# A change to a kernel

A Trainium2 kernel in Tile. Each change is traced through the code before it is run; then its result is given, and at the end why.

## The inputs

From the reference program:

~~~python
kernel_name = 'mk_recurrent_d2_jaxref_r8_4ca49e'
~~~

The reference program's inputs, by name, type and shape:

~~~text
L0_attn_x: float32 [2, 1024, 256]
L0_attn_W_Q: float32 [256, 256]
L0_attn_W_K: float32 [128, 256]
L0_attn_W_V: float32 [128, 256]
L0_attn_W_O: float32 [256, 256]
L0_ffn_lut: float32 [16]
L0_ffn_gate_idx: int32 [688, 256]
L0_ffn_up_idx: int32 [688, 256]
L0_ffn_down_idx: int32 [256, 688]
L1_attn_Wx: float32 [256, 256]
L1_attn_Ww: float32 [256, 256]
L1_attn_bw: float32 [256]
L1_attn_Wk: float32 [256, 256]
L1_attn_Wv: float32 [256, 256]
L1_attn_Wr: float32 [256, 256]
L1_attn_Wout: float32 [256, 256]
L1_attn_gamma: float32 [256]
L1_attn_beta: float32 [256]
L1_ffn_gate_w: float32 [8, 256]
L1_ffn_expert_gate: float32 [8, 176, 256]
L1_ffn_expert_up: float32 [8, 176, 256]
L1_ffn_expert_down: float32 [8, 256, 176]
L1_ffn_shared_gate: float32 [352, 256]
L1_ffn_shared_up: float32 [352, 256]
L1_ffn_shared_down: float32 [256, 352]
~~~

## The kernel

This version passes the check below. Parts that the changes do not touch are left out, as marked.

~~~python
import math
from contextlib import ExitStack
import numpy as np
import concourse.bass as bass
import concourse.tile as tile
from concourse import mybir
from concourse.bass import ts
from concourse._compat import with_exitstack
F32 = mybir.dt.float32
I32 = mybir.dt.int32
AF = mybir.ActivationFunctionType
ALU = mybir.AluOpType
AX = mybir.AxisListType
P = 128
B = 2
S = 1024
NT = B * S
NTC = NT // P
CPB = S // P
E = 256
KC = E // P
NBLK = NT // 512
BC = 512 // P
EPS = 1e-5
HD = 16
KV = 8
SLOT = 32
NQT = 4
HS = 24
INTER = 688
LUT = 16
F0 = [(i * P, min(P, INTER - i * P)) for i in range((INTER + P - 1) // P)]
NF0 = len(F0)
WLUT = 2 * KC * INTER + NF0 * E
NLEV = 7
HALF = P // 2
NH = 64
NE = 8
EI = 176
EH = EI // 2
SH_CH = 2 * EI
FS = [(i * P, min(P, SH_CH - i * P)) for i in range((SH_CH + P - 1) // P)]
NFS = len(FS)
NTILE = (2 * NT + NE * (P - 1)) // P
C_ID = 0
C_BEF = P
C_COL = 2 * P
C_TOK = 3 * P
# ... lines 49 to 61 stand in the diff
        wqkv = att.tile([P, KC, 512], F32, name="wqkv")
        nc.scalar.dma_start(wqkv, wqkv_d)
        rope = att.tile([P, 2, CPB, 8], F32, name="rope")
        nc.scalar.dma_start(rope, rope_d)
        lut = att.tile([P, LUT], F32, name="lut")
# ... lines 67 to 107 stand in the diff
            t = b * CPB + c
            ps = bank(f"xnTp_{t}")
            for kc in range(KC):
                for k in range(2):
                    nc.tensor.transpose(
                        ps[:, (2 * kc + k) * P : (2 * kc + k + 1) * P], xns[t + k][:, ts(kc, P)], ident
                    )
            nc.scalar.copy(
                xnT[:, :, t * P : (t + 2) * P], ps.rearrange("p (k s) -> p k s", k=KC)
            )
        def qkv(b, c):
            t = b * CPB + c
            ps = bank(f"qkv_{t}")
            for kc in range(KC):
                nc.tensor.matmul(
# ... lines 123 to 130 stand in the diff
                    qk,
                    rope[:, which, c : c + 1, :].to_broadcast([P, 2 * HS, 8]),
# ... lines 133 to 139 stand in the diff
                (kn, slice(2 * KV, HS)),
                (qns[b][:, :, c], slice(0, 2 * KV)),
            ):
                def heads(a):
                    return a if dst is kn else a.rearrange("p (t i) d -> p t i d", i=4)
                nc.gpsimd.tensor_tensor(
                    dst[..., 0:8], heads(cs[:, 0, hs, :]), heads(sn[:, 1, hs, :]), ALU.subtract
                )
                nc.gpsimd.tensor_tensor(
                    dst[..., 8:16], heads(cs[:, 1, hs, :]), heads(sn[:, 0, hs, :]), ALU.add
                )
        def turn_k(b, c):
            pk = bank(f"kTp_{b}_{c}")
            pkv = pk.rearrange("p (j k s) -> p j k s", j=2, k=2)
            for j in range(2):
                for k in range(2):
                    nc.tensor.transpose(
                        pkv[:, j, k, :], knat[(c + k) % 4][:, ts(j, 4), :], ident
                    )
            nc.scalar.copy(
                kTs[b][:, :, c * P : (c + 2) * P], pk.rearrange("p (j s) -> p j s", j=2)
            )
        LSTEP = WLUT // 8
        codes = {}
        def decode(piece, j):
            at = slice(piece * LSTEP, (piece + 1) * LSTEP)
            if j == 0:
                codes[piece] = att2.tile([P, LSTEP], I32, tag="idx", name=f"idx_{piece}")
# ... lines 168 to 175 stand in the diff
                nc.gpsimd.tensor_tensor(wlut[:, at], wlut[:, at], dst, ALU.add)
        GROUPS = B * NQT
        UNITS = 16 * GROUPS
        qTs, tops, es, cxs, cts, ctxs = {}, {}, {}, {}, {}, {}
        def turn_q(g, h, tag):
            b, T = divmod(g, NQT)
            ps = bank(f"{tag}p_{g}_{h}")
            for c in range(BC):
                nc.tensor.transpose(ps[:, ts(c, P)], qns[b][:, T, BC * h + c], ident)
# ... lines 185 to 216 stand in the diff
            h, c = divmod(u, 8)
            at = slice(SLOT * i, SLOT * (i + 1))
            ps = bank(f"sc_{n}_{i}")
# ... lines 220 to 245 stand in the diff
        def divide(g, h):
            b, T = divmod(g, NQT)
            if b not in ctxs:
                ctxs[b] = att.tile([P, CPB, E], F32, tag="ctx", name=f"ctx_{b}")
            ps = bank(f"ctp_{g}_{h}")
            ct = cts.pop((g, h))
            for c in range(BC):
                nc.tensor.transpose(ps[:, ts(c, P)], ct[:, ts(c, P)], ident)
            psv = ps.rearrange("p (c i d) -> p c i d", c=BC, i=4)
            rd = att2.tile([P, BC, 4, 1], F32, tag="rd", name=f"rd_{g}_{h}")
            nc.vector.reciprocal(rd, psv[:, :, :, HD : HD + 1])
            nc.vector.tensor_tensor(
                ctxs[b][:, ts(h, BC), ts(T, 4 * HD)].rearrange("p c (i d) -> p c i d", i=4),
                psv[:, :, :, 0:HD],
                rd.to_broadcast([P, BC, 4, HD]),
                ALU.mult,
            )
        def project(b, c):
            t = b * CPB + c
            ps = bank(f"cTp_{t}")
            for kc in range(KC):
                nc.tensor.transpose(ps[:, ts(kc, P)], ctxs[b][:, c, ts(kc, P)], ident)
            cT = att2.tile([P, KC, P], F32, tag="cT", name=f"cT_{t}")
            nc.scalar.copy(cT, ps[:, 0:E].rearrange("p (k s) -> p k s", k=KC))
            po = bank(f"so_{t}")
            for kc in range(KC):
                nc.tensor.matmul(
# ... lines 273 to 291 stand in the diff
                lambda c=c: (norm(1, c), norm(1, c + 1)),
# ... lines 293 to 356 stand in the diff
    tc: tile.TileContext,
    x_d,
    wqkv_d,
    wo_d,
    rope_d,
    lut_d,
    idx_d,
    w1_d,
    gb_d,
    bw_d,
    gate_d,
    wgu_d,
    wd_d,
    wgs_d,
    wds_d,
    cst_d,
    msk_d,
    out_d,
):
    nc = tc.nc
    ctx.enter_context(tc.manual_schedule())
    pers = ctx.enter_context(tc.tile_pool(name="pers", bufs=1))
    small = ctx.enter_context(tc.tile_pool(name="small", bufs=2))
    hbm = ctx.enter_context(tc.tile_pool(name="hbm", bufs=1, space=bass.MemoryType.DRAM))
    def bank2(name):
        return big.tile([P, 2, 512], F32, tag="big", name=name)
    def bank1(name):
        return acc.tile([P, 512], F32, tag="acc", name=name)
    xs = pers.tile([P, NTC, E], F32, name="xs")
    x_v = x_d.rearrange("(c p) e -> p c e", p=P)
    for n in range(NBLK):
        nc.sync.dma_start(xs[:, ts(n, BC), :], x_v[:, ts(n, BC), :])
    cst = pers.tile([P, C_ALL], F32, name="cst")
    nc.gpsimd.dma_start(cst, cst_d)
    ident = cst[:, C_ID : C_ID + P]
    before = cst[:, C_BEF : C_BEF + P]
    cols = cst[:, C_COL : C_COL + P]
    tokid = cst[:, C_TOK : C_TOK + NTC]
    firsts = cst[:, C_TIL : C_TIL + NTILE + 1]
    prio = cst[:, C_PRIO : C_PRIO + NE]
    epst = pers.tile([P, 1], F32, name="epst")
    nc.vector.memset(epst, EPS)
    xnT = pers.tile([P, KC, NT], F32, name="xnT")
    s_sb = pers.tile([P, NTC, E], F32, name="s_sb")
    xn_h = hbm.tile([NT, E], F32, name="xn_h")
    y_h = hbm.tile([NTILE * P, E], F32, name="y_h")
    def normalize(out, src, mean, rstd):
        nc.vector.tensor_scalar(out, src, mean, rstd, ALU.subtract, ALU.mult)
    def transpose_block(srcs, name):
        ps = bank2(name)
        for kc in range(KC):
            for k, s in enumerate(srcs):
                nc.tensor.transpose(ps[:, kc, ts(k, P)], s[:, ts(kc, P)], ident)
        return ps
    def merge(*streams):
        order = sorted(
            ((k + 0.5) / len(st), i, k) for i, st in enumerate(streams) for k in range(len(st))
# ... lines 414 to 429 stand in the diff
    nc.sync.dma_start(wgs, wgs_d)
    wds = moe.tile([P, NFS, E], F32, name="wds")
    nc.sync.dma_start(wds, wds_d)
    wgu = moe.tile([P, KC, NE * 2 * EI], F32, name="wgu")
    nc.sync.dma_start(wgu, wgu_d)
    wd = moe.tile([EH, 2, NE * E], F32, name="wd")
    nc.sync.dma_start(wd, wd_d)
    gb = moe.tile([P, 2, KC], F32, name="gb")
    nc.sync.dma_start(gb, gb_d)
    w1 = moe.tile([P, KC, 6, E], F32, name="w1")
    nc.sync.dma_start(w1, w1_d)
    bw = moe.tile([P, KC], F32, name="bw")
    nc.sync.dma_start(bw, bw_d)
# ... lines 443 to 467 stand in the diff
        for f, (lo, sz) in enumerate(F0):
            nc.tensor.matmul(
                po[:, 0:E],
                hT0[n][:sz, f, ts(k, P)],
                wd0[:sz, f, :],
                start=(f == 0),
                stop=(f == NF0 - 1),
            )
        g = ff0.tile([P, E], F32, tag="g", name=f"g0_{t}")
        nc.scalar.activation(g, po[:, 0:E], AF.Silu)
        sgt = ff0.tile([P, E], F32, tag="sgt", name=f"sgt0_{t}")
        nc.gpsimd.tensor_tensor(sgt, s_sb[:, t, :], g, ALU.mult)
        nc.gpsimd.tensor_tensor(xs[:, t, :], xs[:, t, :], sgt, ALU.add)
    def stats(rows, name):
        mv = small.tile([P, BC, 2], F32, tag="mv", name=f"mv_{name}")
        for k, src in enumerate(rows):
            st = small.tile([P, 6], F32, tag="bst", name=f"bst_{name}_{k}", bufs=4)
            nc.vector.bn_stats(st, src)
            nc.vector.bn_aggr(mv[:, k, :], st)
        sd = small.tile([P, BC], F32, tag="sd", name=f"sd_{name}")
        nc.scalar.activation(sd, mv[:, :, 1], AF.Sqrt, bias=epst)
        rstd = small.tile([P, BC], F32, tag="rstd", name=f"rstd_{name}")
        nc.vector.reciprocal(rstd, sd)
        return mv, sd, rstd
    def norm1(n):
        mv, sd, rstd = stats([xs[:, n * BC + k, :] for k in range(BC)], f"b{n}")
        rows = []
        for k in range(BC):
            t = n * BC + k
            xn = small.tile([P, E], F32, tag="xn", name=f"xn1_{t}", bufs=4)
            normalize(xn, xs[:, t, :], mv[:, k, 0:1], rstd[:, k : k + 1])
            nc.sync.dma_start(xn_h[ts(t, P), :], xn)
            rows.append(xn)
        xrows[n] = rows
        mv2, _, rstd2 = stats(rows, f"c{n}")
        mean = moe.tile([P, BC], F32, name=f"mean2_{n}")
        nc.vector.tensor_tensor(mean, mv2[:, :, 0], sd, ALU.mult)
        nc.vector.tensor_tensor(mean, mean, mv[:, :, 0], ALU.add)
        scale = moe.tile([P, BC], F32, name=f"scale2_{n}")
        nc.vector.tensor_tensor(scale, rstd, rstd2, ALU.mult)
        means2[n], scales2[n] = mean, scale
    def turn1(n):
        ps = transpose_block(xrows.pop(n), f"x1Tp_{n}")
        nc.scalar.copy(xnT[:, :, ts(n, 512)], ps)
    def logits(n):
        ps = bank1(f"logits_{n}")
        psv = ps[:, 0 : BC * NE].rearrange("p (t e) -> p t e", e=NE)
        for k in range(BC):
            for kc in range(KC):
                nc.tensor.matmul(
                    psv[:, k, :],
                    xnT[:, kc, ts(n * BC + k, P)],
                    gate[:, kc, :],
                    start=(kc == 0),
# ... lines 522 to 543 stand in the diff
    rec2 = ctx.enter_context(tc.tile_pool(name="rec2", bufs=2))
    keep = ctx.enter_context(tc.tile_pool(name="keep", bufs=1))
    shp = ctx.enter_context(tc.tile_pool(name="shp", bufs=1))
    hS = {}
    def total(t):
        n, k = divmod(t, BC)
        lo = n * 512 + k % 2 * E
        return xnT[:, k // 2, lo : lo + E]
    def gate_up_s(n, f):
        if f == 0:
            hS[n] = shp.tile([P, NFS, 512], F32, tag="hS", name=f"hS_{n}")
        lo, sz = FS[f]
        ps = bank2(f"gus_{n}_{f}")
        for which in range(2):
            for kc in range(KC):
                nc.tensor.matmul(
                    ps[:sz, which, :],
                    wgs[:, kc, which * SH_CH + lo : which * SH_CH + lo + sz],
                    xnT[:, kc, ts(n, 512)],
                    start=(kc == 0),
                    stop=(kc == KC - 1),
                )
        sg = shp.tile([P, 512], F32, tag="sgs", name=f"sgs_{n}_{f}")
        nc.scalar.activation(sg[:sz], ps[:sz, 0, :], AF.Silu)
        nc.vector.tensor_tensor(hS[n][:sz, f, :], sg[:sz], ps[:sz, 1, :], ALU.mult)
    def down_s(n, k):
        po = bank1(f"ds_{n}_{k}")
        for k2 in range(2):
            for f, (lo, sz) in enumerate(FS):
                nc.tensor.matmul(
                    po[:, ts(k2, E)],
                    hS[n][:sz, f, ts(k + k2, P)],
                    wds[:sz, f, :],
                    start=(f == 0),
                    stop=(f == NFS - 1),
                )
        nc.scalar.copy(xnT[:, k // 2, ts(n, 512)], po)
    def shared(n):
        return [lambda f=f: gate_up_s(n, f) for f in range(NFS)] + [
            lambda k=k: down_s(n, k) for k in range(0, BC, 2)
        ]
    rtp = ctx.enter_context(ExitStack())
    rt_pool = rtp.enter_context(tc.tile_pool(name="route", bufs=1))
    rt_two = rtp.enter_context(tc.tile_pool(name="route2", bufs=2))
    RS = [P, NTC, NE]
# ... lines 589 to 592 left out
    wts = keep.tile([P, 2, NTC], F32, name="wts")
    places = keep.tile([P, NTC, 2], I32, name="places")
# ... lines 595 to 597 left out
    mx, sm, pr = rt("mx", [P, NTC]), rt("sm", [P, NTC]), rt("pr")
    eq, left = rt("eq"), rt("left")
    tops = [rt(f"top{k}", [P, NTC]) for k in range(2)]
    hots = [rt(f"hot{k}") for k in range(2)]
    both, all1 = rt("both"), rt("all1", [P, P])
    pad0, pad1 = rt("pad0", [P, 8 + NTC, NE]), rt("pad1", [P, 8 + NTC, NE])
    begun = rt("begun", [P, NE, NTC])
    ends = [rt(f"ends{k}", [P, 4 + NE]) for k in range(2)]
    nt, base = rt("nt", [P, NE]), rt("base")
    pos, slot = rt("pos", [P, NTC, 2]), rt("slot", [P, NTC, 2])
    past, owner = rt("past", [P, 2 * NTC, NTILE + 1]), rt("owner", [P, NTILE, NE])
    inside, from_ = rt("inside", [P, 2 * NTC, NTILE]), rt("from", [P, NTILE])
    def route_probs():
# ... lines 611 to 615 left out
        nc.vector.tensor_reduce(mx, pl, AX.X, ALU.max)
        nc.vector.tensor_tensor(pl, pl, wide(mx), ALU.subtract)
        nc.scalar.activation(pl, pl, AF.Exp)
        nc.vector.tensor_reduce(sm, pl, AX.X, ALU.add)
        nc.vector.reciprocal(sm, sm)
        nc.vector.tensor_tensor(pr, pl, wide(sm), ALU.mult)
    def route_top(k):
        src = left if k else pr
        first = rt(f"first{k}", [P, NTC])
        nc.vector.tensor_reduce(tops[k], src, AX.X, ALU.max)
        nc.vector.tensor_tensor(eq, src, wide(tops[k]), ALU.is_equal)
        nc.vector.tensor_tensor(eq, eq, prow, ALU.mult)
        nc.vector.tensor_reduce(first, eq, AX.X, ALU.max)
        nc.vector.tensor_tensor(hots[k], eq, wide(first), ALU.is_equal)
        if k == 0:
            nc.vector.scalar_tensor_tensor(left, hots[k], -2.0, pr, ALU.mult, ALU.add)
        else:
            nc.vector.tensor_tensor(both, hots[0], hots[1], ALU.add)
    def route_weights():
        den = rt("den", [P, NTC])
        nc.vector.tensor_tensor(den, tops[0], tops[1], ALU.add)
        nc.vector.tensor_scalar(den, den, 1e-20, None, ALU.add)
        nc.vector.reciprocal(den, den)
        for k in range(2):
            nc.vector.tensor_tensor(wts[:, k, :], tops[k], den, ALU.mult)
    def route_rank():
        flat = both.rearrange("p c e -> p (c e)")
        ps = bank1("rank")
# ... lines 644 to 647 left out
        src, dst = pad0, pad1
        for step in (1, 2, 4, 8):
            nc.vector.tensor_tensor(
                dst[:, 8:, :], src[:, 8:, :], src[:, 8 - step : 8 + NTC - step, :], ALU.add
            )
            src, dst = dst, src
        nc.vector.tensor_tensor(
            begun,
            src[:, 8 + NTC - 1, :].unsqueeze(2).to_broadcast([P, NE, NTC]),
            firsts[:, 0:NTC].unsqueeze(1).to_broadcast([P, NE, NTC]),
            ALU.is_gt,
        )
        nc.vector.tensor_reduce(nt, begun, AX.X, ALU.add)
        nc.vector.tensor_scalar(ends[0][:, 4:], nt, float(P), None, ALU.mult)
        e0, e1 = ends
        for step in (1, 2, 4):
            nc.vector.tensor_tensor(
                e1[:, 4:], e0[:, 4:], e0[:, 4 - step : 4 + NE - step], ALU.add
            )
            e0, e1 = e1, e0
        nc.vector.tensor_tensor(base, src[:, 7 : 7 + NTC, :], psv[:, 0], ALU.add)
# ... lines 669 to 671 left out
        for k in range(2):
            nc.vector.tensor_tensor(eq, hots[k], base, ALU.mult)
            nc.vector.tensor_reduce(pos[:, :, k], eq, AX.X, ALU.add)
# ... lines 675 to 681 left out
        nc.vector.tensor_reduce(from_, owner, AX.X, ALU.add)
        nc.vector.tensor_scalar(what, from_, float(NE - 1), None, ALU.min)
    def route_tiles():
        flat = pos.rearrange("p c k -> p (c k)")
        shape = [P, 2 * NTC, NTILE + 1]
# ... lines 687 to 692 left out
        nc.vector.tensor_reduce(slot.rearrange("p c k -> p (c k)"), past, AX.X, ALU.add)
        nc.vector.tensor_scalar(slot, slot, -1.0, -float(P), ALU.add, ALU.mult)
        nc.vector.tensor_tensor(slot, slot, pos, ALU.add)
        nc.vector.tensor_tensor(
            inside, past[:, :, 0:NTILE], past[:, :, 1 : NTILE + 1], ALU.subtract
        )
        nc.vector.tensor_tensor(
            inside.rearrange("p (c k) t -> p c (k t)", k=2),
            inside.rearrange("p (c k) t -> p c (k t)", k=2),
            tokid.unsqueeze(2).to_broadcast([P, NTC, 2 * NTILE]),
            ALU.mult,
        )
    whop = []
    def route_ids(c):
        if c == 0:
            whop.append(bank1("who"))
        at = rt_two.tile([P, 2, P], F32, tag="at", name=f"at_{c}", bufs=3)
# ... lines 710 to 715 left out
        for k in range(2):
            nc.tensor.matmul(
# ... lines 718 to 721 left out
                stop=(c == NTC - 1 and k == 1),
            )
        if c == NTC - 1:
            nc.vector.tensor_copy(who, whop[0][:, 0:NTILE])
    tiles = {}
    YB = 4
    def fetch(i):
        xg = mt.tile([P, E], F32, tag="xg", name=f"xg_{i}", bufs=3)
        nc.gpsimd.indirect_dma_start(
# ... lines 731 to 733 left out
            in_offset=bass.IndirectOffsetOnAxis(ap=who[:, i : i + 1], axis=0),
        )
        tiles["x", i] = xg
    def turn_x(i):
        ps = bank1(f"xgT_{i}")
        xg = tiles.pop(("x", i))
        for kc in range(KC):
            nc.tensor.transpose(ps[:, ts(kc, P)], xg[:, ts(kc, P)], ident)
        xT = mt.tile([P, KC, P], F32, tag="xT", name=f"xT_{i}")
        nc.scalar.copy(xT, ps[:, 0:E].rearrange("p (k s) -> p k s", k=KC))
        tiles["xT", i] = xT
    def gate_up(i):
        e = nc.tensor.value_load(what[0:1, i : i + 1], min_val=0, max_val=NE - 1)
        tiles["e", i] = e
        ps = bank1(f"gue_{i}")
        xT = tiles.pop(("xT", i))
        for kc in range(KC):
            nc.tensor.matmul(
                ps[:, 0 : 2 * EI],
                xT[:, kc, :],
                wgu[:, kc, bass.ds(e * (2 * EI), 2 * EI)],
# ... lines 755 to 757 left out
        sg = mt.tile([P, EI], F32, tag="sge", name=f"sge_{i}")
        nc.scalar.activation(sg, ps[:, 0:EI], AF.Silu)
        nc.vector.tensor_tensor(sg, sg, ps[:, EI : 2 * EI], ALU.mult)
        tiles["h", i] = sg
    def turn_h(i):
        ps = bank1(f"hgT_{i}")
        h = tiles.pop(("h", i))
        for k in range(2):
            nc.tensor.transpose(ps[:EH, ts(k, P)], h[:, ts(k, EH)], ident)
        hT = mt.tile([EH, 2, P], F32, tag="hTe", name=f"hTe_{i}")
        nc.vector.tensor_copy(hT, ps[:EH, 0 : 2 * P].rearrange("p (k s) -> p k s", k=2))
        tiles["hT", i] = hT
    def down(i):
        ps = bank1(f"dne_{i}")
        e, hT = tiles.pop(("e", i)), tiles.pop(("hT", i))
        for k in range(2):
            nc.tensor.matmul(
                ps[:, 0:E],
                hT[:, k, :],
                wd[:, k, bass.ds(e * E, E)],
# ... lines 778 to 780 left out
        y = mt.tile([P, E], F32, tag="ye", name=f"ye_{i}", bufs=3)
        nc.scalar.copy(y, ps[:, 0:E])
        nc.sync.dma_start(y_h[ts(i, P), :], y)
    def experts():
        steps = []
        for i in range(NTILE + 3):
            for what_, lag in ((fetch, -2), (turn_x, 0), (turn_h, 2), (gate_up, 1), (down, 3)):
                k = i - lag
                if lag == -2 and i == 0:
                    steps.append(lambda: [fetch(j) for j in range(3)])
                elif 0 <= k < NTILE:
                    steps.append(lambda w=what_, k=k: w(k))
        return steps
    def collect(t):
        for k in range(2):
            yk = mt.tile([P, E], F32, tag=f"yk{k}", name=f"yk_{t}_{k}", bufs=YB)
            nc.gpsimd.indirect_dma_start(
# ... lines 798 to 800 left out
                in_offset=bass.IndirectOffsetOnAxis(ap=places[:, t, k : k + 1], axis=0),
            )
            tiles["y", t, k] = yk
    def combine(t):
        g = total(t)
        for k in range(2):
            nc.vector.scalar_tensor_tensor(
                g, tiles.pop(("y", t, k)), wts[:, k, t : t + 1], g, ALU.mult, ALU.add
            )
        nc.scalar.activation(g, g, AF.Silu)
        o = mt.tile([P, E], F32, tag="o", name=f"o_{t}")
        nc.vector.tensor_tensor(o, s_sb[:, t, :], g, ALU.mult)
        nc.vector.tensor_tensor(o, o, xs[:, t, :], ALU.add)
        nc.sync.dma_start(out_d[ts(t, P), :], o)
    def combines(lo, hi):
        steps = [lambda: collect(0), lambda: collect(1)] if lo == 0 else []
        for t in range(lo, hi):
            if t + 2 < NTC:
                steps.append(lambda t=t: collect(t + 2))
            steps.append(lambda t=t: combine(t))
# ... lines 821 to 827 left out
    last = {}
    def rec_setup():
        nc.vector.tensor_scalar(nbw, bw, -1.0, None, ALU.mult)
        nc.vector.memset(zero, 0.0)
        nc.gpsimd.memset(rd, 0.0)
        ps = bank1("wxwp")
        psv = ps.rearrange("p (k d) -> p k d", k=KC)
        for kc in range(KC):
            for k in range(KC):
                nc.tensor.matmul(
                    psv[:, kc, :],
                    w1[:, k, 0, ts(kc, P)],
# ... lines 840 to 844 left out
    def half(par):
        return slice(64 * par, 64 * (par + 1))
    def rows2(n):
        rows = []
        for k in range(BC):
            t = n * BC + k
            x2 = small.tile([P, E], F32, tag="xn", name=f"x2_{t}", bufs=4)
            normalize(x2, xs[:, t, :], means2[n][:, k : k + 1], scales2[n][:, k : k + 1])
            rows.append(x2)
        B_[n, "rows"] = rows
    def turn2(n):
        ps = transpose_block(B_.pop((n, "rows")), f"x2Tp_{n}")
        x2T = rec.tile([P, KC, 512], F32, tag="x2T", name=f"x2T_{n}")
        for kc in range(KC):
            nc.vector.tensor_scalar(
# ... lines 860 to 863 left out
                ALU.mult,
# ... lines 865 to 867 left out
    def project(n, what_):
        wt = {"a": wxw, "r": w1[:, :, 1, :], "k": w1[:, :, 2, :]}[what_]
        pp = bank2(f"{what_}p_{n}")
        for m in range(KC):
            for kc in range(KC):
                nc.tensor.matmul(
                    pp[:, m, :],
                    wt[:, kc, ts(m, P)],
                    B_[n, "x"][:, kc, :],
                    start=(kc == 0),
                    stop=(kc == KC - 1),
                )
        bufs = 2 if what_ == "k" else 1
        dst = rec.tile([P, KC, 512], F32, tag=f"{what_}T", name=f"{what_}T_{n}", bufs=bufs)
        if what_ == "a":
            for m in range(KC):
                nc.scalar.activation(
                    dst[:, m, :], pp[:, m, :], AF.Sigmoid, bias=nbw[:, m : m + 1], scale=-1.0
                )
        elif what_ == "r":
            nc.scalar.activation(dst, pp, AF.Sigmoid)
        else:
            nc.scalar.copy(dst, pp)
        B_[n, what_] = dst
# ... lines 892 to 917 left out
        ps = bank2(f"dia_{n}_{m}")
# ... lines 919 to 945 left out
        ps = bank2(f"lev_{n}_{lev}")
# ... lines 947 to 980 left out
    def turn_k(n):
        kd = B_[n, "k"]
        pt = bank2(f"kTp_{n}")
        for c in range(BC):
            for m in range(KC):
                nc.tensor.transpose(
                    pt[:, c // 2, (c % 2 * KC + m) * P : (c % 2 * KC + m + 1) * P],
                    kd[:, m, ts(c, P)],
                    ident,
                )
        ke = rec.tile([P, BC, E], F32, tag="ke", name=f"ke_{n}")
        nc.scalar.copy(ke.rearrange("p (h c) d -> p h (c d)", h=2), pt)
        B_[n, "ke"] = ke
    def states(n):
# ... lines 995 to 1004 left out
        st = rec2.tile([P, BC, KC, NH], F32, tag="st", name=f"st_{n}")
# ... lines 1006 to 1017 left out
        last[b] = st[:, BC - 1]
    def reads(n):
        v = B_[n, "v"]
        py = bank2(f"y_{n}")
# ... lines 1022 to 1087 left out
    mt = ctx.enter_context(tc.tile_pool(name="mt", bufs=2))
    ex = experts()
    third = (len(ex) + 2) // 3
    for n in range(NBLK):
        beside = ex[n * third : (n + 1) * third]
# ... lines 1093 to 1096 left out
    for step in combines(2 * BC, NTC):
# ... lines 1098 to 1100 left out
def _qkv_rows():
    q = np.empty((2, 2 * KV, 8), np.int64)
    k = np.empty((2, KV, 8), np.int64)
    for half in range(2):
        for dd in range(8):
            d = 8 * half + dd
            for hs in range(2 * KV):
                T, i = divmod(hs, 4)
# ... lines 1109 to 1195 left out
~~~

## The check

Each version is built for the chip and then run in the instruction-level simulator with its race detector on. The run must end, and the outputs must be finite and agree with the reference within bounds. A version can fail by a data race, a semaphore race, a deadlock, NaN or inf, wrong values, a read of memory that it has not written, or a refusal by the build. The simulator fills memory that was never written with NaN and refuses most reads of bytes that still belong to an earlier tile. Tile gives a tile its slot at its first write; tiles of one tag take their slots in the order in which the code first writes them, while other ready work may be reordered; a deadlock over slots is found when the kernel is built.

## Change 1, to the kernel above

~~~diff
--- before.py
+++ after.py
@@ -49,13 +49,14 @@
 C_TIL = C_TOK + NTC
 C_PRIO = C_TIL + NTILE + 1
 C_ALL = C_PRIO + NE
-def attention(nc, tc, xs, xnT, s_sb, wlut, ident, epst, wqkv_d, rope_d, lut_d, idx_d, wo_d):
+def attention(
+    nc, tc, big, b0, small, xs, xnT, s_sb, wlut, ident, epst, wqkv_d, rope_d, lut_d, idx_d, wo_d, tail
+):
     with ExitStack() as st:
         att = st.enter_context(tc.tile_pool(name="att", bufs=1))
         att2 = st.enter_context(tc.tile_pool(name="att2", bufs=2))
         psum = bass.MemoryType.PSUM
         one = st.enter_context(tc.tile_pool(name="one", bufs=3, space=psum))
-        two = st.enter_context(tc.tile_pool(name="two", bufs=2, space=psum))
         ctxp = st.enter_context(tc.tile_pool(name="ctxp", bufs=1, space=psum))
         def bank(name):
             return one.tile([P, 512], F32, tag="one", name=name)
@@ -67,41 +68,40 @@
         nc.gpsimd.dma_start(lut, lut_d)
         wo = att.tile([P, KC, E], F32, name="wo")
         nc.gpsimd.dma_start(wo, wo_d)
-        knat = []
-        for k in range(4):
-            kn = att.tile([P, KV, SLOT], F32, name=f"knat{k}")
+        knat = [att.tile([P, KV, SLOT], F32, name=f"knat{k}") for k in range(4)]
+        qns, kTs, vpads = [], [], []
+        for b in range(B):
+            pool = att if b else b0
+            qns.append(pool.tile([P, NQT, CPB, 4, SLOT], F32, name=f"qn{b}"))
+            kTs.append(pool.tile([P, 2, S], F32, name=f"kT{b}"))
+            vpads.append(pool.tile([P, CPB, KV, SLOT], F32, name=f"vpad{b}"))
+        def pad(b, eng):
+            eng.memset(qns[b], 0.0)
+            eng.memset(vpads[b], 0.0)
+            eng.memset(vpads[b][:, :, :, HD : HD + 1], 1.0)
+        for kn in knat:
             nc.gpsimd.memset(kn, 0.0)
             nc.gpsimd.memset(kn[:, :, HD : HD + 1], -1.0)
-            knat.append(kn)
-        qns, kTs = [], []
-        for b in range(B):
-            qns.append(att.tile([P, NQT, CPB, 4, SLOT], F32, name=f"qn{b}"))
-            kTs.append(att.tile([P, 2, S], F32, name=f"kT{b}"))
-        vpad = att.tile([P, NTC, KV, SLOT], F32, name="vpad")
-        nc.gpsimd.memset(qns[0], 0.0)
-        nc.gpsimd.memset(vpad[:, 0:CPB], 0.0)
-        nc.gpsimd.memset(vpad[:, 0:CPB, :, HD : HD + 1], 1.0)
-        nc.gpsimd.memset(qns[1], 0.0)
-        nc.gpsimd.memset(vpad[:, CPB:NTC], 0.0)
-        nc.gpsimd.memset(vpad[:, CPB:NTC, :, HD : HD + 1], 1.0)
-        mvs, rstds = [], []
-        def stats(b):
-            mv = att.tile([P, CPB, 2], F32, name=f"mv_a{b}")
-            for c in range(CPB):
-                bst = att2.tile([P, 6], F32, tag="bst", name=f"bst_a{b}_{c}", bufs=4)
-                nc.vector.bn_stats(bst, xs[:, b * CPB + c, :])
-                nc.vector.bn_aggr(mv[:, c, :], bst)
-            rstd = att.tile([P, CPB], F32, name=f"rstd_a{b}")
+        pad(0, nc.vector)
+        mvs, rstds = {}, {}
+        def stats(b, lo):
+            mv = att.tile([P, BC, 2], F32, name=f"mv_a{b}_{lo}")
+            for k in range(BC):
+                bst = att2.tile([P, 6], F32, tag="bst", name=f"bst_a{b}_{lo + k}", bufs=4)
+                nc.vector.bn_stats(bst, xs[:, b * CPB + lo + k, :])
+                nc.vector.bn_aggr(mv[:, k, :], bst)
+            rstd = att.tile([P, BC], F32, name=f"rstd_a{b}_{lo}")
             nc.scalar.activation(rstd, mv[:, :, 1], AF.Sqrt, bias=epst)
             nc.vector.reciprocal(rstd, rstd)
-            mvs.append(mv)
-            rstds.append(rstd)
-        xns, rots = {}, {}
+            for k in range(BC):
+                mvs[b, lo + k] = mv[:, k, 0:1]
+                rstds[b, lo + k] = rstd[:, k : k + 1]
+        xns = {}
         def norm(b, c):
             t = b * CPB + c
-            xn = att2.tile([P, E], F32, tag="xn", name=f"xn0_{t}", bufs=4)
+            xn = small.tile([P, E], F32, tag="xn", name=f"xn0_{t}", bufs=4)
             nc.vector.tensor_scalar(
-                xn, xs[:, t, :], mvs[b][:, c, 0:1], rstds[b][:, c : c + 1], ALU.subtract, ALU.mult
+                xn, xs[:, t, :], mvs[b, c], rstds[b, c], ALU.subtract, ALU.mult
             )
             xns[t] = xn
         def turn_x(b, c):
@@ -123,8 +123,8 @@
                     ps, xnT[:, kc, ts(t, P)], wqkv[:, kc, :], start=(kc == 0), stop=(kc == KC - 1)
                 )
             qk = ps[:, 0:384].rearrange("p (h d) -> p h d", d=8)
-            cs = att2.tile([P, 2, HS, 8], F32, tag="cs", name=f"cs_{t}", bufs=1)
-            sn = att2.tile([P, 2, HS, 8], F32, tag="sn", name=f"sn_{t}", bufs=1)
+            cs = att2.tile([P, 2, HS, 8], F32, tag="cs", name=f"cs_{t}")
+            sn = att2.tile([P, 2, HS, 8], F32, tag="sn", name=f"sn_{t}")
             for dst, which in ((cs, 0), (sn, 1)):
                 nc.vector.tensor_tensor(
                     dst.rearrange("p a h d -> p (a h) d"),
@@ -133,7 +133,7 @@
                     ALU.mult,
                 )
             nc.scalar.copy(
-                vpad[:, t, :, 0:HD], ps[:, 384:512].rearrange("p (k d) -> p k d", d=HD)
+                vpads[b][:, c, :, 0:HD], ps[:, 384:512].rearrange("p (k d) -> p k d", d=HD)
             )
             kn = knat[c % 4]
             for dst, hs in (
@@ -168,8 +168,8 @@
                 nc.sync.dma_start(codes[piece], idx_d[:, at])
             dst = wlut[:, at]
             if j:
-                dst = att2.tile([P, LSTEP], F32, tag="pick", name=f"pick_{piece}_{j}")
-            nc.vector.tensor_scalar(
+                dst = att2.tile([P, LSTEP], F32, tag="pick", name=f"pick_{piece}_{j}", bufs=1)
+            nc.gpsimd.tensor_scalar(
                 dst, codes[piece], float(j), lut[:, j : j + 1], ALU.is_equal, ALU.mult
             )
             if j:
@@ -185,32 +185,43 @@
             qT = att2.tile([P, 512], F32, tag=tag, name=f"{tag}_{g}_{h}")
             nc.scalar.copy(qT, ps)
             qTs[tag, g, h] = qT
-        def largest(n, pair):
+        def largest(n, pair, apart=False):
             g, u = divmod(n, 16)
             b, T = divmod(g, NQT)
             c, half = divmod(u, 2)
-            if half == 0 and pair == 0:
+            if (g, c) not in tops:
                 tops[g, c] = att2.tile([P, 2, 4], F32, tag="top", name=f"top_{g}_{c}", bufs=4)
-            ps = two.tile([P, 2, 512], F32, tag="two", name=f"mx_{n}_{pair}")
+            if apart:
+                banks = [bank(f"mx_{n}_{pair}_{k}") for k in range(2)]
+            else:
+                ps = big.tile([P, 2, 512], F32, tag="big", name=f"mx_{n}_{pair}")
+                banks = [ps[:, k, :] for k in range(2)]
             qT = qTs["qTa", g, c // BC]
             for k in range(2):
                 i = 2 * pair + k
                 at = slice(SLOT * i, SLOT * (i + 1))
                 nc.tensor.matmul(
-                    ps[:, k, :],
+                    banks[k],
                     qT[at, ts(c % BC, P)],
                     kTs[b][at, T // 2, ts(half, 512)],
                     start=True,
                     stop=True,
                 )
-            nc.vector.tensor_reduce(
-                tops[g, c][:, half, ts(pair, 2)], ps, AX.X, ALU.max
-            )
-            if half == 1 and pair == 1:
+            if apart:
+                for k in range(2):
+                    i = 2 * pair + k
+                    nc.vector.tensor_reduce(
+                        tops[g, c][:, half, i : i + 1], banks[k], AX.X, ALU.max
+                    )
+            else:
+                nc.vector.tensor_reduce(tops[g, c][:, half, ts(pair, 2)], ps, AX.X, ALU.max)
+            done[g, c] = done.get((g, c), 0) + 1
+            if done[g, c] == 4:
                 top = tops.pop((g, c))
                 nc.vector.tensor_tensor(
                     qns[b][:, T, c, :, HD], top[:, 0, :], top[:, 1, :], ALU.max
                 )
+        done = {}
         def weigh(n, i):
             g, u = divmod(n, 16)
             b, T = divmod(g, NQT)
@@ -220,26 +231,29 @@
             nc.tensor.matmul(
                 ps, kTs[b][at, T // 2, ts(c, P)], qTs["qTb", g, h][at, :], start=True, stop=True
             )
-            e = att2.tile([P, 512], F32, tag="e", name=f"e_{n}_{i}", bufs=13)
+            e = att2.tile([P, 512], F32, tag="e", name=f"e_{n}_{i}", bufs=14)
             nc.scalar.activation(e, ps, AF.Exp, scale=1.0 / math.sqrt(E))
             es[n, i] = e
+        summed = {}
         def gather(n):
-            if n < 0:
+            if not 0 <= n < UNITS:
                 return
             g, u = divmod(n, 16)
             b, T = divmod(g, NQT)
             h, c = divmod(u, 8)
-            if c == 0:
+            k = summed.get((g, h), 0)
+            if k == 0:
                 cxs[g, h] = ctxp.tile([P, 512], F32, tag="cx", name=f"cx_{g}_{h}")
             for i in range(4):
                 nc.tensor.matmul(
                     cxs[g, h][SLOT * i : SLOT * (i + 1), :],
-                    vpad[:, b * CPB + c, 4 * (T // 2) + i, :],
+                    vpads[b][:, c, 4 * (T // 2) + i, :],
                     es.pop((n, i)),
-                    start=(c == 0),
-                    stop=(c == CPB - 1),
-                )
-            if c == CPB - 1:
+                    start=(k == 0),
+                    stop=(k == CPB - 1),
+                )
+            summed[g, h] = k + 1
+            if k == CPB - 1:
                 ct = att2.tile([P, 512], F32, tag="ct", name=f"ct_{g}_{h}", bufs=1)
                 nc.scalar.copy(ct, cxs.pop((g, h)))
                 cts[g, h] = ct
@@ -273,19 +287,27 @@
                     po[:, 0:E], cT[:, kc, :], wo[:, kc, :], start=(kc == 0), stop=(kc == KC - 1)
                 )
             nc.scalar.copy(s_sb[:, t, :], po[:, 0:E])
-        AHEAD = 12
-        stats(0)
-        for c in range(0, CPB + 4, 2):
-            if c < CPB:
-                norm(0, c)
-                norm(0, c + 1)
-                turn_x(0, c)
-            if 2 <= c < CPB + 2:
-                qkv(0, c - 2)
-                qkv(0, c - 1)
-            if c >= 4:
-                turn_k(0, c - 4)
-        stats(1)
+        stats(0, 0)
+        for c in range(BC):
+            norm(0, c)
+        turn_x(0, 0)
+        stats(0, BC)
+        for c in range(0, CPB, 2):
+            qkv(0, c)
+            qkv(0, c + 1)
+            if c + 4 < CPB:
+                norm(0, c + 4)
+                norm(0, c + 5)
+            else:
+                stats(1, c % BC * 2)
+            if c + 2 < CPB:
+                turn_x(0, c + 2)
+            if c >= 2:
+                turn_k(0, c - 2)
+        pad(1, nc.gpsimd)
+        turn_q(0, 0, "qTa")
+        turn_k(0, CPB - 2)
+        turn_q(0, 1, "qTa")
         fill, proj = [], []
         for c in range(0, CPB, 2):
             fill += [
@@ -293,64 +315,65 @@
                 lambda c=c: turn_x(1, c),
                 lambda c=c: qkv(1, c),
                 lambda c=c: qkv(1, c + 1),
-                None,
+                lambda: None,
                 lambda c=c: turn_k(1, c),
             ]
         decodes = [(piece, j) for piece in range(8) for j in range(LUT)]
-        turn_q(0, 0, "qTa")
-        turn_q(0, 1, "qTa")
-        for n in range(AHEAD):
-            largest(n, 0)
-            largest(n, 1)
-            if n == AHEAD - 2:
+        AHEAD = 10
+        ahead = [[(n, pair) for n in range(UNITS)] for pair in range(2)]
+        def top(pair, apart=False):
+            if ahead[pair]:
+                largest(*ahead[pair].pop(0), apart)
+        for k in range(2 * AHEAD):
+            top(k % 2, apart=(k % 3 == 2))
+            if k == 2 * 9 - 1:
                 turn_q(0, 0, "qTb")
-        for n in range(0, UNITS + 2, 2):
-            on = n < UNITS
-            a, m = n, n + AHEAD
-            ahead = m < UNITS
-            def top(k, pair):
-                if ahead:
-                    largest(m + k, pair)
-            def wt(k, i):
-                if on:
-                    weigh(a + k, i)
-            wt(0, 3)
-            top(0, 0)
-            wt(1, 2)
-            wt(1, 3)
-            top(1, 0)
-            for _ in range(3 if n % 4 else 2):
-                if decodes and on:
-                    decode(*decodes.pop(0))
-            wt(0, 2)
-            wt(1, 0)
-            if (n + 2) % 8 == 0 and n + 2 < UNITS:
-                turn_q((n + 2) // 16, (n + 2) // 8 % 2, "qTb")
-            if (m + 2) % 8 == 0 and m + 2 < UNITS:
-                turn_q((m + 2) // 16, (m + 2) // 8 % 2, "qTa")
-            gather(a - 2)
-            wt(1, 1)
-            top(0, 1)
-            wt(0, 0)
-            top(1, 1)
-            wt(0, 1)
-            gather(a - 1)
+        ORDER = (
+            "g01 w20 w21 m1 g31 w23 w22 m0 g11 w02 w33 m0 g20 w31 w00 m1 m1 w01 w30 w11 m1 w10"
+            " w03 m0 w12 m0 w13 w32"
+        ).split()
+        PERIODS = UNITS // 4
+        beside = None
+        for r in range(PERIODS + 1):
+            last = r == PERIODS
+            if not ahead[1] and beside is None:
+                beside = tail()
+            for q, op in enumerate(ORDER):
+                if op[0] == "w" and not last:
+                    weigh(4 * r + int(op[1]), int(op[2]))
+                elif op[0] == "m":
+                    top(int(op[1]))
+                elif op[0] == "g":
+                    gather(4 * (r - int(op[2])) + int(op[1]))
+                if op == "m1" and q == 15:
+                    for _ in range(4):
+                        if decodes:
+                            decode(*decodes.pop(0))
+                    if fill:
+                        fill.pop(0)()
+                    for f in proj[:1]:
+                        f()
+                    del proj[:1]
+                if beside and q in (2, 6, 11, 15, 20, 24):
+                    beside.pop(0)()
+            half = (r + 1) // 2 if r % 2 else (r + 4) // 2
+            if half < 2 * GROUPS:
+                turn_q(half // 2, half % 2, "qTb" if r % 2 else "qTa")
             if fill:
-                f = fill.pop(0)
-                if f:
-                    f()
-            for f in proj[:2]:
+                fill.pop(0)()
+            for f in proj[:1]:
                 f()
-            del proj[:2]
-            late = a - 6
-            if late > 0 and late % 8 == 0:
-                g, h = divmod(late // 8 - 1, 2)
+            del proj[:1]
+            if r >= 2 and r % 2 == 0:
+                g, h = divmod(r // 2 - 1, 2)
                 divide(g, h)
                 if h == 1 and g % NQT == NQT - 1:
                     proj += [lambda b=g // NQT, c=c: project(b, c) for c in range(CPB)]
-        divide(GROUPS - 1, 1)
-        for c in range(CPB):
-            project(B - 1, c)
+        assert not (fill or decodes)
+        while proj or beside:
+            for f in (proj, beside):
+                if f:
+                    f.pop(0)()
 @with_exitstack
 def two_layer_kernel(
     ctx: ExitStack,
@@ -414,16 +437,52 @@
         )
         for _, i, k in order:
             streams[i][k]()
+    big = ctx.enter_context(tc.tile_pool(name="big", bufs=2, space=bass.MemoryType.PSUM))
     ffw = ctx.enter_context(ExitStack())
-    wpool = ffw.enter_context(tc.tile_pool(name="ffw", bufs=1))
+    wpool = ffw.enter_context(tc.tile_pool(name="ffw", bufs=1, side="right"))
     wlut = wpool.tile([P, WLUT], F32, name="wlut")
     wg0 = wlut[:, 0 : KC * INTER].rearrange("p (k f) -> p k f", k=KC)
     wu0 = wlut[:, KC * INTER : 2 * KC * INTER].rearrange("p (k f) -> p k f", k=KC)
     wd0 = wlut[:, 2 * KC * INTER :].rearrange("p (k f) -> p k f", k=NF0)
-    attention(nc, tc, xs, xnT, s_sb, wlut, ident, epst, wqkv_d, rope_d, lut_d, idx_d, wo_d)
-    big = ctx.enter_context(tc.tile_pool(name="big", bufs=2, space=bass.MemoryType.PSUM))
+    hT0 = {}
+    def gate_up0(n, f, which):
+        if f == 0 and which == 0:
+            hT0[n] = pool0[0].tile([P, NF0, 512], F32, tag="hT", name=f"h0_{n}")
+        lo, sz = F0[f]
+        if which == 0:
+            hT0["ps"] = bank2(f"gu0_{n}_{f}")
+        ps = hT0["ps"]
+        w = (wg0, wu0)[which]
+        for kc in range(KC):
+            nc.tensor.matmul(
+                ps[:sz, which, :],
+                w[:, kc, lo : lo + sz],
+                xnT[:, kc, ts(n, 512)],
+                start=(kc == 0),
+                stop=(kc == KC - 1),
+            )
+        if which == 1:
+            sg = pool0[0].tile([P, 512], F32, tag="sg", name=f"sg0_{n}_{f}")
+            nc.scalar.activation(sg[:sz], ps[:sz, 0, :], AF.Silu)
+            nc.vector.tensor_tensor(hT0[n][:sz, f, :], sg[:sz], ps[:sz, 1, :], ALU.mult)
+    EARLY = 2
+    pool0 = []
+    seq0 = ExitStack()
+    def tail():
+        seq0.close()
+        pool0.append(ffw.enter_context(tc.tile_pool(name="ff0", bufs=2, side="right")))
+        return [
+            lambda n=n, f=f, w=w: gate_up0(n, f, w)
+            for n in range(EARLY)
+            for f in range(NF0)
+            for w in range(2)
+        ]
+    b0 = seq0.enter_context(tc.tile_pool(name="b0", bufs=1, side="right"))
+    attention(
+        nc, tc, big, b0, small, xs, xnT, s_sb, wlut, ident, epst, wqkv_d, rope_d, lut_d, idx_d, wo_d, tail
+    )
     acc = ctx.enter_context(tc.tile_pool(name="acc", bufs=4, space=bass.MemoryType.PSUM))
-    moe = ctx.enter_context(tc.tile_pool(name="moe", bufs=1, side="right"))
+    moe = ctx.enter_context(tc.tile_pool(name="moe", bufs=1))
     gate = moe.tile([P, KC, NE], F32, name="gate")
     nc.sync.dma_start(gate, gate_d)
     wgs = moe.tile([P, KC, 2 * SH_CH], F32, name="wgs")
@@ -443,25 +502,8 @@
     msk = moe.tile([P, NLEV, HALF], I32, name="msk")
     nc.sync.dma_start(msk, msk_d)
     pl = moe.tile([P, NTC, NE], F32, name="lg")
-    ff0 = ffw.enter_context(tc.tile_pool(name="ff0", bufs=2))
-    hT0, xrows, means2, scales2 = {}, {}, {}, {}
-    def gate_up0(n, f):
-        if f == 0:
-            hT0[n] = ff0.tile([P, NF0, 512], F32, tag="hT", name=f"h0_{n}")
-        lo, sz = F0[f]
-        ps = bank2(f"gu0_{n}_{f}")
-        for which, w in ((0, wg0), (1, wu0)):
-            for kc in range(KC):
-                nc.tensor.matmul(
-                    ps[:sz, which, :],
-                    w[:, kc, lo : lo + sz],
-                    xnT[:, kc, ts(n, 512)],
-                    start=(kc == 0),
-                    stop=(kc == KC - 1),
-                )
-        sg = ff0.tile([P, 512], F32, tag="sg", name=f"sg0_{n}_{f}")
-        nc.scalar.activation(sg[:sz], ps[:sz, 0, :], AF.Silu)
-        nc.vector.tensor_tensor(hT0[n][:sz, f, :], sg[:sz], ps[:sz, 1, :], ALU.mult)
+    ff0 = pool0[0]
+    xrows, means2, scales2 = {}, {}, {}
     def down0(n, k):
         t = n * BC + k
         po = bank1(f"d0_{t}")
@@ -522,22 +564,24 @@
                     stop=(kc == KC - 1),
                 )
         nc.vector.tensor_copy(pl[:, ts(n, BC), :], psv)
-    for f in range(NF0):
-        gate_up0(0, f)
+    def pair0(n, f):
+        gate_up0(n, f, 0)
+        gate_up0(n, f, 1)
     for n in range(NBLK):
-        if n + 1 < NBLK:
-            gate_up0(n + 1, 0)
         for k in range(BC):
             down0(n, k)
         if n + 1 < NBLK:
-            gate_up0(n + 1, 1)
+            more = [lambda f=f: pair0(n + 2, f) for f in range(NF0)] if n + 2 < NBLK else []
             norm1(n)
-            for f in range(2, NF0):
-                gate_up0(n + 1, f)
+            for f, step in enumerate(more):
+                step()
+                if f == 2:
+                    turn1(n)
                 if f == 3:
-                    turn1(n)
-                if f == 4:
                     logits(n)
+            if not more:
+                turn1(n)
+                logits(n)
     norm1(NBLK - 1)
     ffw.close()
     rec = ctx.enter_context(tc.tile_pool(name="rec", bufs=1))
~~~

### Trace

1. Hunks in order.
- `attention` now receives `big`, `b0`, `small`, `tail`. PSUM pool `two` is gone.
- Setup: `qn0`, `kT0`, `vpad0` move to `b0`. `vpad` splits per batch. `stats` works on half a batch. `xn` uses `small`, tag "xn", bufs 4.
- `qkv`: `cs` and `sn` get 2 slots, and V goes to `vpads[b][:, c]`.
- `decode`: GpSimd `tensor_scalar`, `pick` bufs 1.
- `largest`: tag "big", or two "one" banks when `apart`. `weigh`: "e" bufs 14. `gather`: start and stop come from `summed`.
- Main loop: periods of 4 units driven by `ORDER`, with new places for `turn_q`, `fill`, `proj`, `divide` and `tail`.
- Outer kernel: `big` opens early, `wlut` and `ff0` go right, `moe` goes left, and `gate_up0` is split by `which`.

2. PSUM. In attention: `big` 2 x 2 banks, `one` 3, `ctxp` 1, so 8. Afterwards `big` 4 and `acc` 4, so 8. It fits. The two row tiles of one `largest` call go to `banks[0]` and `banks[1]`, which are separate banks in both forms. The PSUM section of the Trainium skill warns about two row tiles in one bank; that does not arise here.

3. SBUF, old against new per partition. `xn` leaves `att2` (-4096), `cs`/`sn` +3072, `pick` -2144, `e` +2048, so about -1.1 KiB, plus a few small `mv` tiles. `b0` holds 16384 + 8192 + 8192 = 32768 bytes. `ff0` takes hT 2 x 12288, sg 2 x 2048, g and sgt 2 x 1024 each = 32768. The swap in `tail` adds nothing.

4. Prologue. Four `norm`s fill the four "xn" slots and `turn_x(0, 0)` reads the first two. At c=0 `norm(0,4)` and `norm(0,5)` reuse those two. At c=2 tiles 6 and 7 follow `turn_x(0,2)`. `stats(1, c % BC * 2)` gives lo=0 at c=4 and lo=4 at c=6, so both halves exist. `knat[0]` is rewritten by `qkv(0,4)` after `turn_k(0,0)`, which ran in trip c=2. `pad(1, nc.gpsimd)` precedes every `qkv(1, ...)` in `fill`.

5. Are maxima ready for "qTb"? At k=17 both pairs have run n=0..8, so c=0..3 are complete before `turn_q(0, 0, "qTb")`. Later, half h is turned at the end of r=2h-1, when n up to 8h+9 is done and 8h+7 is needed. For "qTa", half h is turned at r=2h-4, with n up to 8h-3 done: its own maxima are not yet written to column HD, and the half two back (ending at 8h-9) is finished. Its first reader n=8h falls in r=2h-3. Both tags hold with 2 slots.

6. "e" with 14 slots. A period starts with 12 live tiles (units 0, 1, 3 of r-1). `g01` leaves 8, `w20 w21` 10, `g31` 6, `w23 w22` 8, `g11` 4, `w02 w33` 6, `g20` 2, then ten weighs make 12. Under strict rotation w23 takes the slot of w02 of r-1, freed by `g01`; w22 takes that of w33, freed by `g31`. At the end w13 and w32 take slots freed by `g20`. No cycle.

7. `cx` with one slot. Units 0..7 are gathered as 2 (r=0); 0, 3, 1, 6 (r=1); 4, 7, 5 (r=2). Unit 10 comes after unit 5, so `k == CPB - 1` closes the group first. `divide(0,0)` at the end of r=2 finds `ct`. At r=32, `g20` asks for unit 130 and returns, while 124, 127 and 125 finish the last group.

8. Fill and decode. `fill` has 24 entries at two a period, gone by r=11, before half 8 is turned at r=12. Decodes: 128 at four a period, r=0..31. `tail` runs at r=30, when 118 entries at 4 a period are exhausted. Unfinished then is piece 7, columns 3752..4287, inside `wd0` (from 2752). `gate_up0` reads only below 2752. Batch 0's q, k and v have no reader left at r=30. Nothing wrong here.

9. Now "ctx": `ctxs[b] = att.tile(..., tag="ctx", name=f"ctx_{b}")` in pool `att`, bufs=1, so `ctx_0` and `ctx_1` share one slot. Are all eight `project(0, c)` issued before `divide(4, 0)` first writes `ctx_1`? `divide` runs at even r with `divmod(r // 2 - 1, 2)`. r=16 gives (3,1) and appends eight projects, after that period's pops. Pops are one at q=15 (`ORDER[15]` is indeed "m1") and one at period end, `del proj[:1]` each. r=17 issues c=0, 1; r=18 issues c=2, 3. Then, at the end of r=18, `divide(4, 0)` finds b=1 not in `ctxs` and writes `ctx_1`. Projects c=4..7, which read `ctxs[0]`, come only in r=19 and r=20. The old loop deleted two per two-unit trip over four trips, exactly eight before the next divide.

10. Can the slot still come free? The multiply into `ctx_1` waits for `ctx_0`'s last transposes in `project(0, 7)`. The kernel uses `tc.manual_schedule()`, so written order is presumably kept. On VectorE, the blocked multiply precedes the r=19 `tensor_reduce`s. TensorE must issue r=19's `largest` calls before project 4 at q=15: m1, m0, m0, m1 need four "big" tiles from two slots, released only by those reduces. With the written order kept, the reduces stay behind the multiply. The loop closes: multiply, `ctx_0` release, project 4..7, `largest`, reduce, multiply. Only free reordering past the stalled divide could avoid it.

11. Remaining places. `hT` has two slots: `pair0(n + 2, ...)` follows all `down0(n, k)`. `turn1(n)` overwrites block n of `xnT` after its `gate_up0` reads. The GpSimd `tensor_scalar` touches SBUF only. None of these fails.

12. Weighing. The one fault found is the single "ctx" slot requested with four batch-0 projections still unissued. It depends on loop counts, not timing, and would be met at build, before any simulated value. Forecast: a slot deadlock. The residual doubt is how strictly the manual schedule holds written order.

Verdict before the run: it deadlocks (chance of passing: 7 in 100).

### Result

The version deadlocked.

~~~text
DeadlockException: Deadlock detected!
Tile ctx_1_3321 (needed by I-3329, InstTensorTensor from kernel.py::271) is waiting for a slot of tag 'ctx' of pool 'att' (bufs=1); all of that tag's slots are held by ctx_0_916.
Tile mx_87_0_3375 (needed by I-3376, InstMatmult from kernel.py::203) is waiting for a slot of tag 'big' of pool 'big' (bufs=2); all of that tag's slots are held by mx_86_0_3359, mx_86_1_3343.
If the tiles on a line above must be live at the same time, raise bufs= for their tag or give some of them another tag.
  line 1236, in kernel: with tile.TileContext(nc) as tc:
~~~

## Trying a fix

Steps 9 and 10 found this: ctx_1_3321 waits on ctx_0_916, and mx_87_0_3375 waits behind mx_86_0_3359 and mx_86_1_3343. All eight batch-0 projections must precede `divide(4, 0)`; two pops per site supply that without the 8192 bytes of a second slot.

~~~diff
--- before.py
+++ after.py
@@ -352,7 +352,7 @@
                     if fill:
                         fill.pop(0)()
-                    for f in proj[:1]:
+                    for f in proj[:2]:
                         f()
-                    del proj[:1]
+                    del proj[:2]
                 if beside and q in (2, 6, 11, 15, 20, 24):
                     beside.pop(0)()
@@ -362,7 +362,7 @@
             if fill:
                 fill.pop(0)()
-            for f in proj[:1]:
+            for f in proj[:2]:
                 f()
-            del proj[:1]
+            del proj[:2]
             if r >= 2 and r % 2 == 0:
                 g, h = divmod(r // 2 - 1, 2)
~~~

Two pops at each of two places issue projections 0..3 in r=17 and 4..7 in r=18, the last before the divide that first writes `ctx_1`. That is exactly eight, with none to spare. Each projection evacuates its "one" banks before the next, and no SBUF is added. What remains is a fault hidden by the deadlock, such as the space total once `b0` and the attention pools stand together, or the GpSimd decode. Chance of passing: 80 in 100.

The patched version passed the check.

The pass confirms that four projections a period let the build order "ctx" and that no second fault was hidden; the patched version was not run on a chip. The patch cures the fault for the check. It gives up the thinner spread of one projection per site: batch 0's eight now fall in r=17 and r=18 instead of r=17 to r=20. A second slot for tag "ctx" in `divide` is another place to mend, and no run tested its space. The try says that all eight projections must precede `divide(4, 0)`; that is enough, but stricter than needed. Their reads of `ctx_0` only must not stand behind work that waits on that divide's write.

## Why change 1 failed

A tile takes its slot at its first write, and a slot is free only after the last use of the tile that holds it. With one slot, no reader of the old tile may therefore stand, in its engine's order or through another tag, behind something that waits on the next tile's first write. Here projects 4 to 7 stood on TensorE behind `largest` calls whose "big" slots are freed by reduces that stood on VectorE behind the multiply into `ctx_1`. Before the change, `del proj[:2]` ran in each of the four trips between two divides, which issued all eight.

On a chip. The build stops while the instructions are being ordered, so no program exists and nothing reaches a chip.

The trace in hindsight. The forecast was right, by the real cause. Step 9 decided it by counting the projections issued before the next first write, and step 10 drew the ring through "big". Both hold.

Step 10 rested partly on a guess, that `manual_schedule` "presumably" keeps written order. The deadlock agrees with that and settles the doubt over reordering past the stalled divide here. The order of "e" slots in step 6 and the `cx` order in step 7 fit the patched version, which passed and keeps both.

To carry over. When a loop is re-timed and deferred readers are drained from a list, count how many are issued between the append and the next first write of a bufs=1 tag, and compare that with the list's length. If some are left over, trace whether any of them stands behind work that waits on that write.
